# A change to a kernel

A Trainium2 kernel in raw Bass. Each change is traced through the code before it is run; then its result is given, and at the end why.

## The inputs

From the reference program:

~~~python
kernel_name = 'mk_gnn_preln_d2_gnn_r8_f19c20'
~~~

The reference program's inputs, by name, type and shape:

~~~text
x: float32 [6250, 128]
src: int32 [206250]
dst: int32 [206250]
edge_attr_64: float32 [206250, 64]
L0_gnn_W1: float32 [128, 128]
L0_gnn_b1: float32 [128]
L0_gnn_W2: float32 [128, 128]
L0_gnn_b2: float32 [128]
L1_gnn_u: float32 [64, 64]
L1_gnn_w1: float32 [256, 256]
L1_gnn_b1: float32 [256]
L1_gnn_w2: float32 [256, 256]
L1_gnn_b2: float32 [256]
L1_gnn_w3: float32 [256, 128]
L1_gnn_b3: float32 [128]
~~~

## The kernel

This version passes the check below. Parts that the changes do not touch are left out, as marked.

~~~python
from contextlib import ExitStack
import concourse.bass as bass
from concourse import mybir
ALU = mybir.AluOpType
ACT = mybir.ActivationFunctionType
AX = mybir.AxisListType
F32 = mybir.dt.float32
F16 = mybir.dt.float16
I32 = mybir.dt.int32
I16 = mybir.dt.int16
P = 128
N, F = 6250, 128
E = 206250
# ... lines 14 to 45 stand in the diff
            return ctx.enter_context(nc.sbuf_tensor(name, shape, dt))
        def ps(name, shape, ctx):
            return ctx.enter_context(nc.psum_tensor(name, shape, F32))
        def sem(name, ctx=top):
            return ctx.enter_context(nc.semaphore(name))
        def scratch(name, shape, dt):
            return nc.dram_tensor(name, shape, dt, kind="Internal").ap()
# ... lines 53 to 59 stand in the diff
        adj_d = scratch("adj_d", (P, HI, NP), F16)
        agg_d = scratch("agg_d", (EF, NP), F32)
# ... lines 62 to 73 stand in the diff
        class Chain:
            def __init__(self, eng, s):
                self.eng, self.s, self.n = eng, s, 0
            def step(self, ins):
                self.n += 1
                ins.then_inc(self.s, 1)
            def wait(self):
                self.eng.wait_ge(self.s, self.n)
            def link(self, ins):
                self.step(ins)
                self.wait()
# ... lines 85 to 88 left out
        def gate(eng, s, value):
            eng.wait_ge(s, value)
            eng.sem_inc(s_gate, 1)
# ... lines 92 to 118 left out
        with ExitStack() as ph:
            src_i = sb("src_i", [EPR, EPC], I32, ph)
            dst_i = sb("dst_i", [EPR, EPC], I32, ph)
# ... lines 122 to 128 stand in the diff
            heads_i = sb("heads_i", [1, NSR], I16, ph)
            heads = sb("heads", [1, NSR], F32, ph)
            heads_b = sb("heads_b", [P, NSR], F32, ph)
            rows = sb("rows", [P, HI, SR], I16, ph)
            cmp = sb("cmp", [P, 4, SR], F16, ph)
            cnt = sb("cnt", [P, HI], F32, ph)
            cnt2 = sb("cnt2", [P, HI], F32, ph)
            row_i = sb("row_i", [P, HI], I32, ph)
            firstT = sb("firstT", [HI, P], F32, ph)
            nextT = sb("nextT", [HI, P], F32, ph)
# ... lines 139 to 148 stand in the diff
            m, r, w, y = (sb(f"ln1_{n}", [P, HI], F32, ph) for n in "mrwy")
# ... lines 150 to 155 stand in the diff
            s_pads = sem("s_pads", ph)
            s_stored = sem("s_stored", ph)
            s_heads = sem("s_heads", ph)
# ... lines 159 to 162 left out
            s_firstT_p = sem("s_firstT_p", ph)
            s_firstT = sem("s_firstT", ph)
            s_first_d = sem("s_first_d", ph)
# ... lines 166 to 171 stand in the diff
            s_pad = sem("s_pad1", ph)
            s_x = sem("s_x1", ph)
            s_lnvar = sem("s_lnvar", ph)
            s_lnroot = sem("s_lnroot", ph)
            s_heads_f = sem("s_heads_f", ph)
            block = ph.enter_context(nc.Block())
            @block.sync
            def _(sp):
                sp.dma_start(dst_i[:, :], dst.rearrange("(p c) -> p c", p=EPR)).then_inc(s_edges, 16)
                sp.dma_start(src_i[:, :], src.rearrange("(p c) -> p c", p=EPR)).then_inc(s_edges, 16)
                sp.wait_ge(s_pad, 1)
                load_nodes(sp, h, s_x)
                sp.wait_ge(s_codes, 1)
                sp.dma_start(dst_d[0:E].rearrange("(p c) -> p c", p=EPR), dst16[:, :]).then_inc(s_stored, 16)
                sp.wait_ge(s_pads, 2)
                sp.dma_start(dst_d[E:EP].rearrange("(p c) -> p c", p=P), dstpad[:, :]).then_inc(s_stored, 16)
                sp.wait_ge(s_stored, 32)
                with nc.allow_non_contiguous_dma(reason="one element of each row, once"):
                    sp.dma_start(heads_i[:, :], dst_d[0:NSR * SR].rearrange("(a r c) -> a r c", a=1, c=SR)[:, :, 0]
                                 ).then_inc(s_heads, 16)
# ... lines 192 to 212 stand in the diff
                               allow_small_or_imprecise_dtypes=True).then_inc(s_iota, 1)
                nc.gpsimd.iota(tgt[:, :], [[P, HI]], base=0, channel_multiplier=1,
# ... lines 215 to 230 stand in the diff
                    if k % SB == 0:
                        pool.wait_ge(s_rows_i, k // SB + 1)
                    nc.gpsimd.indirect_dma_start(
                        out=rows[:, k, :], out_offset=None,
                        in_=dst_d[0:NSR * SR].rearrange("(r c) -> r c", c=SR),
                        in_offset=bass.IndirectOffsetOnAxis(ap=row_i[:, k:k + 1], axis=0)).then_inc(s_rows[k // SB], 16)
            @block.vector
            def _(dve):
# ... lines 239 to 248 left out
                nc.vector.scalar_tensor_tensor(out=ql[:, :, 0], in0=dst_i[:, :], scalar=float(HI), in1=hi_i[:, :],
                                               op0=ALU.mult, op1=ALU.add).then_inc(s_codes, 1)
# ... lines 251 to 265 left out
                def act_root():
                    ch.link(nc.vector.tensor_copy(w[:, :], m[:, :]))
                    dve.sem_inc(s_lnvar, 1)
# ... lines 269 to 272 left out
                for k in range(HI):
# ... lines 274 to 276 left out
                    ch.step(nc.vector.tensor_scalar(cmp[:, k % 4, :], rows[:, k, :], tgt[:, k:k + 1], None,
                                                    ALU.is_lt, ALU.add, accum_out=cnt2[:, k:k + 1]))
                ch.wait()
                nc.vector.scalar_tensor_tensor(out=cnt[:, :], in0=cnt[:, :], scalar=float(SR), in1=cnt2[:, :],
# ... lines 281 to 296 stand in the diff
                ch.link(nc.vector.tensor_copy(rounds_i[:, :], rnd[:, :]))
                dve.wait_ge(s_root, 1)
                inverse_root(ch, disT[:, :], rootT[:, :], nextT[:, :], tmpT[:, :])
# ... lines 300 to 303 left out
            def _(act):
                act.wait_ge(s_lnvar, 1)
                nc.scalar.activation(r[:, :], m[:, :], ACT.Sqrt).then_inc(s_lnroot, 1)
                act.wait_ge(s_var, 1)
                nc.scalar.activation(rootT[:, :], nextT[:, :], ACT.Sqrt).then_inc(s_root, 1)
            @block.tensor
            def _(pe):
                pe.wait_ge(s_iota, 9)
                pe.wait_ge(s_heads_f, 1)
                nc.tensor.matmul(heads_p[:, 0:NSR], ones[:, :], heads[:, :], start=True, stop=True
# ... lines 314 to 319 stand in the diff
            AU = 7
            rows = sb("arows", [P, AU, AC, EF], F32, ph)
            adst = sb("adst", [P, AU, AC], I16, ph)
            arel = sb("arel", [P, AU, 2, AC], F32, ph)
            hot = sb("ahot", [P, AU, AC, GN], F32, ph)
            agg = sb("agg", [EF, NP], F32, ph)
# ... lines 326 to 328 left out
            want = sb("want", [P, NG], F32, ph)
# ... lines 330 to 352 left out
            block = ph.enter_context(nc.Block())
# ... lines 354 to 356 left out
            def _(pool):
# ... lines 358 to 364 left out
                nc.gpsimd.tensor_scalar(sdis[:, :], dis[:, :], SC1, 0.0, ALU.mult, ALU.add).then_inc(s_sdis, 1)
# ... lines 366 to 371 left out
            def _(act):
                for i, (k, n) in enumerate(BATCH):
                    act.wait_ge(s_turned, i + 1)
                    if i >= 2:
                        act.wait_ge(s_hT[i % 2], 16 * (i // 2))
                    nc.scalar.copy(hT[:, i % 2, 0:n * P], tp[:, 0:n * P]).then_inc(s_kept, 1)
                    act.wait_ge(s_kept, i + 1)
                    act.dma_start(hT_d[:, k * P:(k + n) * P], hT[:, i % 2, 0:n * P]).then_inc(s_hT[i % 2], 16)
                act.wait_ge(s_t, 1)
                nc.scalar.copy(g_hi[:, :, :], t[:, :, :]).then_inc(s_hi, 1)
                for q in range(2):
                    act.wait_ge(s_hT[q], 16 * len(BATCH[q::2]))
            @block.sync
            def _(sp):
                rounds = attr_rounds(sp)
                with sp.Fori(0, rounds) as r:
                    gate(sp, s_off, r + 1)
                    with sp.Fori(0, NG // AU) as i:
                        for k in range(AU):
                            at = sp.value_load(at_i[0:1, bass.ds(AU * i + k, 1)], min_val=0, max_val=E - ASLOTS)
                            sp.wait_ge(s_summed, (r * (NG // AU) + i) * AU + (k + 1))
# ... lines 393 to 398 left out
                sp.wait_ge(s_done, rounds)
# ... lines 400 to 402 left out
            def _(pe):
                rounds = attr_rounds(pe)
                pe.sem_inc(s_summed, AU)
                for i, (k, n) in enumerate(BATCH):
                    if i >= 1:
                        pe.wait_ge(s_kept, i)
                    for c in range(n):
                        ins = nc.tensor.transpose(tp[:, c * P:(c + 1) * P], h[:, k + c, :], ident[:, :])
                    ins.then_inc(s_turned, 1)
                with pe.Fori(0, rounds) as r:
                    with pe.Fori(0, NG // AU) as i:
                        for k in range(AU):
                            pe.wait_ge(s_loaded[k], (r * (NG // AU) + i + 1) * 32)
                            pe.wait_ge(s_hot, (r * (NG // AU) + i) * AU + (k + 1))
                            pe.wait_ge(s_added, (r * (NG // AU) + i) * AU + (k + 1))
                            for c in range(AC):
                                ins = nc.tensor.matmul(agg_p[k][:, :], rows[:, k, c, :], hot[:, k, c, :],
                                                       start=(c == 0), stop=(c == AC - 1))
                            ins.then_inc(s_summed, 1)
            @block.vector
            def _(dve):
# ... lines 424 to 430 stand in the diff
                    nc.vector.tensor_tensor(agg[:, bass.ds(g * GN, GN)], agg[:, bass.ds(g * GN, GN)],
                                            agg_p[k][:, :], ALU.add).then_inc(s_added, 1)
                def hot_group(r, i, k):
                    n = (r * (NG // AU) + i) * AU + k
                    g = AU * i + k
                    dve.wait_ge(s_loaded[k], (r * (NG // AU) + i + 1) * 32)
# ... lines 437 to 440 left out
                    nc.vector.scalar_tensor_tensor(out=arel[:, k, 1, :], in0=adst[:, k, :],
                                                   scalar=gbase[:, bass.ds(g, 1)], in1=arel[:, k, 0, :],
                                                   op0=ALU.add, op1=ALU.add).then_inc(s_dve, 1)
                    dve.wait_ge(s_dve, 2 * n + 3)
                    nc.vector.tensor_tensor(hot[:, k, :, :], iota_n[:, :].unsqueeze(1).to_broadcast([P, AC, GN]),
                                            arel[:, k, 1, :].unsqueeze(2).to_broadcast([P, AC, GN]),
                                            ALU.is_equal).then_inc(s_hot, 1)
                LAG = 3
                with dve.Fori(0, rounds) as r:
# ... lines 450 to 467 left out
                    gate(dve, s_added, (r + 1) * NG + AU)
                    nc.vector.tensor_scalar(want[:, :], want[:, :], float(ASLOTS), None, ALU.add
                                            ).then_inc(s_done, 1)
                    gate(dve, s_done, r + 1)
        operand_ctx.close()
        def load_rounds(eng):
# ... lines 474 to 491 stand in the diff
                evicted = sem(f"evicted{layer}", ph)
                saved = sem(f"saved{layer}", ph)
                dense_done = sem(f"dense_done{layer}", ph)
                taken = sem(f"taken{layer}", ph)
                zeroed = sem(f"zeroed{layer}", ph)
                block = ph.enter_context(nc.Block())
                def either(eng, build):
                    rounds = load_rounds(eng)
                    if layer == 1:
                        build(eng, rounds)
                    else:
                        with eng.If(rounds > 1):
# ... lines 504 to 565 stand in the diff
                        nc.vector.tensor_tensor(
                            total[:, bass.ds(b * BN, BN)], total[:, bass.ds(b * BN, BN)],
                            dense_p[:, bass.ds(b % 2, 1), 0:BN].rearrange("p b n -> p (b n)"), ALU.add
# ... lines 569 to 619 stand in the diff
                    filler = g_hi[:, 0:BN // P + 1, :].rearrange("p h f -> p (h f)")[:, 0:BN]
                    def open_block(r, b):
                        gate(pe, evicted, r * NW + b * (BG * GW) + (BG * GW + 4))
                        gate(pe, taken, r * NB + b + 1)
                        nc.tensor.matmul(bank(b), zeros[:, :], filler, start=True, stop=False)
                    def multiply(b, j, k):
                        part = adj[:, bass.ds(b % 2, 1), bass.ds(j * HG + k, 1), :].rearrange("p b h n -> p (b h n)")
                        for g in (g_hi, g_lo):
                            nc.tensor.matmul(bank(b), g[:, bass.ds(j * HG + k, 1), :].rearrange("p h f -> p (h f)"),
                                             part, start=False, stop=False)
                    def close_block(b):
                        nc.tensor.matmul(bank(b), zeros[:, :], filler, start=False, stop=True
# ... lines 632 to 651 stand in the diff
                                    multiply(NB - 1, j, k)
                            close_block(NB - 1)
                    either(pe, build)
        def first_layer_end(total):
            with ExitStack() as ph:
# ... lines 657 to 661 left out
                mx = sb("mx1", [P, NB], F32, ph)
                m1 = sb("m1", [P, 1], F32, ph)
                sdis = sb("sdis2", [P, HI], F32, ph)
                node = sb("node", [P, HI, F], F32, ph)
# ... lines 666 to 679 left out
                block = ph.enter_context(nc.Block())
                @block.sync
                def _(sp):
                    sp.dma_start(disb[:, :], dis_d.rearrange("(a n) -> a n", a=1).to_broadcast([P, NP])
                                 ).then_inc(s_cur, 16)
                    sp.dma_start(cur[:, :], hT_d).then_inc(s_cur, 16)
                    sp.dma_start(W_sb[:, :], W1).then_inc(s_w, 16)
                    with nc.allow_non_contiguous_dma(reason="a bias, one element per partition"):
                        sp.dma_start(b_sb[:, :], b1.rearrange("(p a) -> p a", a=1)).then_inc(s_w, 16)
                    sp.wait_ge(s_hn, NB)
                    sp.dma_start(h1T_d, hn[:, :]).then_inc(s_out, 16)
                    sp.wait_ge(s_out, 16)
                @block.gpsimd
                def _(pool):
                    pool.wait_ge(s_max, 1)
                    nc.gpsimd.partition_all_reduce(m1[:, :], m1[:, :], P, bass.bass_isa.ReduceOp.max
                                                   ).then_inc(s_all, 1)
                @block.vector
                def _(dve):
# ... lines 699 to 712 left out
                    nc.vector.tensor_reduce(m1[:, :], mx[:, :], AX.X, ALU.max).then_inc(s_max, 1)
# ... lines 714 to 733 left out
                def _(act):
                    act.wait_ge(s_w, 32)
                    for c in range(NB):
                        act.wait_ge(s_lin, c + 1)
                        nc.scalar.activation(hn[:, c * BN:(c + 1) * BN], lin_p[:, c % 2, 0:BN], ACT.Relu,
                                             bias=b_sb[:, 0:1]).then_inc(s_hn, 1)
                    for i, (k, n) in enumerate(BATCH):
                        act.wait_ge(s_node, i + 1)
                        nc.scalar.copy(g_hi[:, k:k + n, :], node[:, k:k + n, :]).then_inc(s_hi, 1)
                @block.tensor
                def _(pe):
# ... lines 745 to 751 left out
                    pe.wait_ge(s_hn, NB)
                    for i, (k, n) in enumerate(BATCH):
                        if i >= 4:
                            pe.wait_ge(s_node, i - 3)
                        for c in range(n):
                            ins = nc.tensor.transpose(tp[:, i % 4, c, :], hn[:, (k + c) * P:(k + c + 1) * P],
                                                      ident[:, :])
                        ins.then_inc(s_turned, 1)
        def second_layer_and_mlp():
# ... lines 761 to 769 left out
            with ExitStack() as ph:
# ... lines 771 to 839 left out
                block = ph.enter_context(nc.Block())
# ... lines 841 to 848 left out
                def _(sp):
# ... lines 850 to 861 left out
                    def program(sp, one_round):
                        def load(i, h, n):
# ... lines 864 to 866 left out
                            if one_round:
                                gate(sp, dense_done, c + 1)
                                sp.dma_start(adj_in[:, h, :, 0:w], adj_d[:, :, cols]).then_inc(adj_ready[h], 16)
# ... lines 870 to 895 left out
                def _(pool):
                    with pool.Fori(0, NC // 2) as i:
                        for h in range(2):
                            c = i * 2 + h
                            gate(pool, y_added, c + 3)
                            pool.dma_start(out[bass.ds(c * CW, CW), :].rearrange("(c p) f -> p c f", p=P),
                                           xt[:, h, :, :]).then_inc(stored[h], 16)
                    pool.wait_ge(y_added, NC + 3)
                    pool.dma_start(out[(HI - 1) * P:N, :], xt[0:TAIL, 0, 0, :]).then_inc(stored[0], 16)
                    for h in range(2):
                        pool.wait_ge(stored[h], 16 * (NC // 2 + 1 - h))
                @block.vector
                def _(dve):
                    dve.sem_inc(y_added, 2)
                    dve.sem_inc(mixed, 2)
                    dve.wait_ge(s_w, 16 * 11)
                    dve.wait_ge(s_uc, 1)
                    nc.vector.tensor_tensor(c1_sb[:, :], c1_sb[:, :], lin_p[:, 0:M1], ALU.add).then_inc(s_c1, 1)
                    def program(dve, one_round):
                        def finish(i, h, n):
                            c = i * 2 + h
                            w = n * P
                            step = [0]
                            def link(ins):
                                step[0] += 1
                                ins.then_inc(s_chain, 1)
                                dve.wait_ge(s_chain, c * CHAIN + step[0])
# ... lines 923 to 944 left out
                            dve.wait_ge(s_chain, c * CHAIN + step[0])
# ... lines 946 to 965 left out
                            dve.sem_inc(s_chain, CHAIN - step[0])
# ... lines 967 to 977 left out
                def _(act):
                    act.wait_ge(s_w, 16 * 11)
                    act.wait_ge(s_c1, 1)
                    def program(act, one_round):
                        def take(i, h, n):
# ... lines 983 to 985 left out
                            nc.scalar.copy(tot[:, h, 0:n * P], dense_p[:, h, 0:n * P]).then_inc(tot_ready, 1)
                        def finish(i, h, n):
# ... lines 988 to 995 left out
                            for k in range(n):
                                ins = nc.scalar.activation(hl[:, k, :], xt[:, h, k, :], ACT.Relu,
                                                           bias=shift[:, k:k + 1], scale=rstd[:, k:k + 1])
                            ins.then_inc(hl_ready, 1)
                            for z, bias, zp_done, z_ready in ((z1, c1_sb, z1p_done, z1_ready),
                                                              (z2, c2_sb, z2p_done, z2_ready)):
                                gate(act, zp_done, c + 1)
                                for q in range(M1):
                                    ins = nc.scalar.activation(z[:, q, 0:w], zz_p[:, q, 0:w], ACT.Identity,
                                                               bias=bias[:, q:q + 1])
                                ins.then_inc(z_ready, 1)
# ... lines 1007 to 1016 left out
                def _(pe):
                    pe.sem_inc(dense_done, 2)
# ... lines 1019 to 1065 left out
                    def multiply(i, h, n, between):
                        c = i * 2 + h
                        pe.wait_ge(adj_ready[h], (i + 1) * 16)
                        if two_before(i):
                            gate(pe, tot_ready, c - 1)
                        for k in range(HI):
                            for g in (g_hi, g_lo):
                                ins = nc.tensor.matmul(dense_p[:, h, 0:n * P], g[:, k, :], adj_in[:, h, k, 0:n * P],
                                                       start=(k == 0 and g is g_hi),
                                                       stop=(k == HI - 1 and g is g_lo))
                            if k % HG == HG - 1 and k // HG < len(between):
                                between[k // HG]()
                        ins.then_inc(dense_done, 1)
# ... lines 1079 to 1099 left out
                def _(sp):
                    with sp.If(load_rounds(sp) > 1):
                        sp.dma_start(total_d, total[:, :]).then_inc(s_total, 16)
                        sp.wait_ge(s_total, 16)
                    with sp.Else():
                        sp.sem_inc(s_gate, 1)
# ... lines 1106 to 1130 left out
~~~

## The check

Each version is built for the chip and then run in the instruction-level simulator with its race detector on. The run must end, and the outputs must be finite and agree with the reference within bounds. A version can fail by a data race, a semaphore race, a deadlock, NaN or inf, wrong values, a read of memory that it has not written, or a refusal by the build. The simulator fills memory that was never written with NaN and refuses most reads of bytes that still belong to an earlier tile.

## Change 1, to the kernel above

~~~diff
--- before.py
+++ after.py
@@ -14,32 +14,39 @@
 HI = -(-N // P)
 NP = HI * P
 TAIL = N - (HI - 1) * P
-WN = 8
+PN = 2
+MV = PN * HI
+WP = 4
+WN = WP * PN
 NW = NP // WN
-WC = 3
-WSLOTS = WC * P
-MV = WN * HI
 GW = 8
+UW = 4
+UP = UW * WP
+GU = GW // UW
 GN = GW * WN
 NG = NW // GW
 BG = 7
 NB = NG // BG
 BN = BG * GN
 HG = HI // BG
+BP = BN // PN
+TP = BP // 2
+NT2 = 2 * NB
 AC = 19
 ASLOTS = AC * P
 EF = 64
 EPR, EPC = 125, 1650
-PADC = 1622
+PADC = 2
 EP = E + P * PADC
 SB = 7
 SR = 512
 NSR = -(-E // SR)
 BIG = 8192.0
+FAR = 1e6
 SC1 = 4096.0
 TOP = 16384.0
 EPS = 1e-5
-ROUNDS = -(-E // WSLOTS) + 1
+ROUNDS = -(-E // P) + 1
 def build(nc, x, src, dst, attr, W1, b1, W2, b2, u, w1, c1, w2, c2, w3, c3, out):
     with ExitStack() as top:
         def sb(name, shape, dt, ctx=top):
@@ -53,7 +60,7 @@
         ql_d = scratch("ql_d", (EP, 2), F32)
         dst_d = scratch("dst_d", (EP,), I16)
         first_d = scratch("first_d", (NP + P,), F32)
-        win_d = scratch("win_d", (NW + WN,), F32)
+        group_d = scratch("group_d", (NG + 2,), F32)
         dis_d = scratch("dis_d", (NP,), F32)
         hT_d = scratch("hT_d", (F, NP), F32)
         h1T_d = scratch("h1T_d", (F, NP), F32)
@@ -62,12 +69,12 @@
         ident = sb("ident", [P, P], F32)
         ones = sb("ones", [1, P], F32)
         dis = sb("dis", [P, HI], F32)
-        winf = sb("winf", [P, NW + WN], F32)
-        win_i = sb("win_i", [1, NW], I32)
+        gstart = sb("gstart", [P, NG + 2], F32)
+        pstart = sb("pstart", [TP, NT2], F32)
+        pcode = sb("pcode", [TP, NT2], F32)
         rounds_i = sb("rounds_i", [1, 2], I32)
         iota_mv = sb("iota_mv", [P, MV], F16)
-        iota_lo = sb("iota_lo", [P, P, WC], F16)
-        wcode = sb("wcode", [P, NW], F32)
+        iota_lo = sb("iota_lo", [P, P], F16)
         g_hi = sb("g_hi", [P, HI, F], F16)
         g_lo = sb("g_lo", [P, HI, F], F16)
         inv = sb("inv", [P, 1], F32)
@@ -122,7 +129,7 @@
             hi_i = sb("hi_i", [EPR, EPC], I32, ph)
             ql = sb("ql", [EPR, EPC, 2], F32, ph)
             dst16 = sb("dst16", [EPR, EPC], I16, ph)
-            qlpad = sb("qlpad", [P, PADC], F32, ph)
+            qlpad = sb("qlpad", [P, PADC * 2], F32, ph)
             dstpad = sb("dstpad", [P, PADC], I16, ph)
             rel = sb("rel", [P, P], F32, ph)
             tgt = sb("tgt", [P, HI], F32, ph)
@@ -139,10 +146,11 @@
             disT = sb("disT", [HI, P], F32, ph)
             rootT = sb("rootT", [HI, P], F32, ph)
             tmpT = sb("tmpT", [HI, P], F32, ph)
-            winT = sb("winT", [HI, P // WN], F32, ph)
+            groupT = sb("groupT", [HI, P // GN], F32, ph)
+            pairT = sb("pairT", [HI, P // PN], F32, ph)
+            mxT = sb("mxT", [HI, 1], F32, ph)
             endc = sb("endc", [1, P], F32, ph)
             cap = sb("cap", [1, 2, ROUNDS], F32, ph)
-            len_w = sb("len_w", [1, NW], F32, ph)
             len_g = sb("len_g", [1, NG], F32, ph)
             mx = sb("mx", [1, 2], F32, ph)
             rnd = sb("rnd", [1, 2], F32, ph)
@@ -150,6 +158,7 @@
             heads_p = ps("heads_p", [P, 512], ph)
             firstT_p = ps("firstT_p", [HI, P], ph)
             dis_p = ps("dis_p", [P, HI], ph)
+            mx_p = ps("mx_p", [1, HI], ph)
             s_edges = sem("s_edges", ph)
             s_iota = sem("s_iota", ph)
             s_codes = sem("s_codes", ph)
@@ -166,6 +175,8 @@
             s_next = sem("s_next", ph)
             s_root = sem("s_root", ph)
             s_var = sem("s_var", ph)
+            s_mxT = sem("s_mxT", ph)
+            s_mx_p = sem("s_mx_p", ph)
             s_disT = sem("s_disT", ph)
             s_dis_p = sem("s_dis_p", ph)
             s_dve = sem("s_dve", ph)
@@ -192,21 +203,23 @@
                 sp.wait_ge(s_codes, 2)
                 sp.dma_start(ql_d[0:E, :].rearrange("(p c) t -> p (c t)", p=EPR),
                              ql[:, :, :].rearrange("p c t -> p (c t)")).then_inc(s_stored, 16)
-                for half in range(2):
-                    sp.dma_start(ql_d[E:EP, :].rearrange("(q p c) t -> q p (c t)", q=2, p=P)[half],
-                                 qlpad[:, :]).then_inc(s_stored, 16)
+                sp.dma_start(ql_d[E:EP, :].rearrange("(p c) t -> p (c t)", p=P), qlpad[:, :]).then_inc(s_stored, 16)
                 sp.wait_ge(s_firstT, 1)
                 sp.dma_start(first_d[0:NP].rearrange("(p c) -> p c", p=HI), firstT[:, :]).then_inc(s_first_d, 16)
                 sp.dma_start(first_d[NP:NP + P].rearrange("(a c) -> a c", a=1), endc[:, :]).then_inc(s_first_d, 16)
-                sp.dma_start(win_d[0:NW].rearrange("(p c) -> p c", p=HI), winT[:, :]).then_inc(s_first_d, 16)
-                sp.dma_start(win_d[NW:NW + WN].rearrange("(a c) -> a c", a=1), endc[:, 0:WN]).then_inc(s_first_d, 16)
+                sp.dma_start(group_d[0:NG].rearrange("(p c) -> p c", p=HI), groupT[:, :]).then_inc(s_first_d, 16)
+                sp.dma_start(group_d[NG:NG + 2].rearrange("(a c) -> a c", a=1), endc[:, 0:2]).then_inc(s_first_d, 16)
                 sp.wait_ge(s_first_d, 64)
                 sp.dma_start(nextT[:, :], first_d[1:NP + 1].rearrange("(p c) -> p c", p=HI)).then_inc(s_next, 16)
-                sp.dma_start(winf[:, :], win_d.rearrange("(a c) -> a c", a=1).to_broadcast([P, NW + WN])
+                sp.dma_start(gstart[:, :], group_d.rearrange("(a c) -> a c", a=1).to_broadcast([P, NG + 2])
                              ).then_inc(s_next, 16)
+                with nc.allow_non_contiguous_dma(reason="every other node's first edge, once"):
+                    sp.dma_start(pstart[:, :], first_d[0:NP].rearrange("(b p t) -> p b t", p=TP, t=PN)[:, :, 0]
+                                 ).then_inc(s_next, 16)
                 sp.wait_ge(s_disT, 1)
                 sp.dma_start(dis_d.rearrange("(p c) -> p c", p=HI), rootT[:, :]).then_inc(s_stored, 16)
-                sp.wait_ge(s_stored, 96)
+                sp.wait_ge(s_next, 48)
+                sp.wait_ge(s_stored, 80)
             @block.gpsimd
             def _(pool):
                 nc.gpsimd.iota(rel[:, :], [[1, P]], base=0, channel_multiplier=-1,
@@ -215,16 +228,16 @@
                                allow_small_or_imprecise_dtypes=True).then_inc(s_iota, 1)
                 nc.gpsimd.iota(iota_mv[:, :], [[1, MV]], base=0, channel_multiplier=0,
                                allow_small_or_imprecise_dtypes=True).then_inc(s_iota, 1)
-                nc.gpsimd.iota(iota_lo[:, :, :], [[1, P], [0, WC]], base=0, channel_multiplier=0,
+                nc.gpsimd.iota(iota_lo[:, :], [[1, P]], base=0, channel_multiplier=0,
                                allow_small_or_imprecise_dtypes=True).then_inc(s_iota, 1)
                 nc.gpsimd.memset(ones[:, :], 1.0).then_inc(s_iota, 1)
                 nc.gpsimd.memset(dstpad[:, :], int(BIG)).then_inc(s_pads, 1)
-                nc.gpsimd.memset(qlpad[:, :], -1.0).then_inc(s_pads, 1)
-                nc.gpsimd.iota(cap[:, 0, :], [[WSLOTS, ROUNDS]], base=0, channel_multiplier=0,
+                nc.gpsimd.memset(qlpad[:, :], FAR).then_inc(s_pads, 1)
+                nc.gpsimd.iota(cap[:, 0, :], [[P, ROUNDS]], base=0, channel_multiplier=0,
                                allow_small_or_imprecise_dtypes=True).then_inc(s_iota, 1)
                 nc.gpsimd.iota(cap[:, 1, :], [[ASLOTS, ROUNDS]], base=0, channel_multiplier=0,
                                allow_small_or_imprecise_dtypes=True).then_inc(s_iota, 1)
-                nc.gpsimd.iota(wcode[:, :], [[MV, NW]], base=0, channel_multiplier=0,
+                nc.gpsimd.iota(pcode[:, :], [[MV * TP, NT2]], base=0, channel_multiplier=MV,
                                allow_small_or_imprecise_dtypes=True).then_inc(s_iota, 1)
                 nc.gpsimd.memset(endc[:, :], float(E)).then_inc(s_iota, 1)
                 for k in range(HI):
@@ -281,16 +294,16 @@
                                                op0=ALU.mult, op1=ALU.add).then_inc(s_first, 1)
                 dve.wait_ge(s_firstT_p, 1)
                 ch.link(nc.vector.tensor_copy(firstT[:, :], firstT_p[:, :]))
-                nc.vector.tensor_copy(winT[:, :], firstT[:, 0:P:WN]).then_inc(s_firstT, 1)
-                dve.wait_ge(s_next, 32)
+                nc.vector.tensor_copy(groupT[:, :], firstT[:, 0:P:GN]).then_inc(s_firstT, 1)
+                dve.wait_ge(s_next, 48)
+                ch.link(nc.vector.tensor_tensor(pairT[:, :], nextT[:, PN - 1:P:PN], firstT[:, 0:P:PN], ALU.subtract))
+                nc.vector.tensor_reduce(mxT[:, :], pairT[:, :], AX.X, ALU.max).then_inc(s_mxT, 1)
                 ch.link(nc.vector.tensor_tensor(nextT[:, :], nextT[:, :], firstT[:, :], ALU.subtract))
                 nc.vector.tensor_scalar(nextT[:, :], nextT[:, :], 1.0, 1.0, ALU.add, ALU.max).then_inc(s_var, 1)
-                nc.vector.tensor_copy(win_i[:, :], winf[0:1, 0:NW])
-                ch.step(nc.vector.tensor_tensor(len_w[:, :], winf[0:1, 1:NW + 1], winf[0:1, 0:NW], ALU.subtract))
-                ch.link(nc.vector.tensor_tensor(len_g[:, :], winf[0:1, GW:NW + GW:GW], winf[0:1, 0:NW:GW],
-                                                ALU.subtract))
-                ch.step(nc.vector.tensor_reduce(mx[:, 0:1], len_w[:, :], AX.X, ALU.max))
-                ch.link(nc.vector.tensor_reduce(mx[:, 1:2], len_g[:, :], AX.X, ALU.max))
+                ch.link(nc.vector.tensor_tensor(len_g[:, :], gstart[0:1, 1:NG + 1], gstart[0:1, 0:NG], ALU.subtract))
+                ch.step(nc.vector.tensor_reduce(mx[:, 1:2], len_g[:, :], AX.X, ALU.max))
+                dve.wait_ge(s_mx_p, 1)
+                ch.link(nc.vector.tensor_reduce(mx[:, 0:1], mx_p[:, :], AX.X, ALU.max))
                 for k in range(2):
                     ch.link(nc.vector.tensor_scalar(cap[:, k, :], cap[:, k, :], mx[:, k:k + 1], None, ALU.is_lt,
                                                     ALU.add, accum_out=rnd[:, k:k + 1]))
@@ -314,6 +327,8 @@
                                  ).then_inc(s_heads_p, 1)
                 pe.wait_ge(s_first, 1)
                 nc.tensor.transpose(firstT_p[:, :], cnt[:, :], ident[:, :]).then_inc(s_firstT_p, 1)
+                pe.wait_ge(s_mxT, 1)
+                nc.tensor.transpose(mx_p[:, :], mxT[:, :], ident[0:HI, 0:HI]).then_inc(s_mx_p, 1)
                 pe.wait_ge(s_disT, 1)
                 nc.tensor.transpose(dis_p[:, :], rootT[:, :], ident[0:HI, 0:HI]).then_inc(s_dis_p, 1)
         with ExitStack() as ph:
@@ -424,7 +439,7 @@
                 ch = Chain(dve, s_dve)
                 dve.sem_inc(s_added, AU)
                 dve.wait_ge(s_const, 4)
-                ch.link(nc.vector.tensor_copy(want[:, :], winf[:, 0:NW:GW]))
+                ch.link(nc.vector.tensor_copy(want[:, :], gstart[:, 0:NG]))
                 rounds = attr_rounds(dve)
                 def add_group(n, g, k):
                     dve.wait_ge(s_summed, n + (AU + 1))
@@ -474,18 +489,22 @@
             return eng.value_load(rounds_i[0:1, 0:1], min_val=1, max_val=ROUNDS)
         def aggregate(layer, total):
             with ExitStack() as ph:
-                RING = BG
-                slots = sb(f"slots{layer}", [P, RING, GW, WC, 2], F32, ph)
-                code = sb(f"code{layer}", [P, RING, GW, WC], F32, ph)
-                lo = sb(f"lo{layer}", [P, RING, GW, WC], F16, ph)
-                mv = sb(f"mv{layer}", [P, GW, WC, MV], F16, ph)
-                st = sb(f"st{layer}", [P, GW, P, WC], F16, ph)
+                start = sb(f"start{layer}", [TP, NT2], F32, ph)
+                start_i = sb(f"start_i{layer}", [TP, 2, 2], I32, ph)
+                ql = sb(f"ql{layer}", [TP, 2, 2, P, 2], F32, ph)
+                code = sb(f"code{layer}", [P, 2, 2, BP, 2], F16, ph)
+                mv = sb(f"mv{layer}", [P, GU, UP, MV], F16, ph)
+                st = sb(f"st{layer}", [P, GU, UP, P], F16, ph)
                 adj = sb(f"adj{layer}", [P, 2, HI, BN], F16, ph)
                 zeros = sb(f"zeros{layer}", [P, P], F16, ph)
                 win_p = ps(f"win_p{layer}", [P, 4, 512], ph)
                 dense_p = ps(f"dense_p{layer}", [P, 2, 512], ph)
-                s_slots = [sem(f"s_slots{layer}_{h}", ph) for h in range(2)]
-                slots_ready = sem(f"slots_ready{layer}", ph)
+                code_p = ps(f"code_p{layer}", [P, 2, 2, TP], ph)
+                fetched = [sem(f"fetched{layer}_{h}", ph) for h in range(2)]
+                s_start = sem(f"s_start{layer}", ph)
+                indices = sem(f"indices{layer}", ph)
+                relative = sem(f"relative{layer}", ph)
+                turned = sem(f"turned{layer}", ph)
                 codes_ready = sem(f"codes_ready{layer}", ph)
                 hot_ready = sem(f"hot_ready{layer}", ph)
                 built = sem(f"built{layer}", ph)
@@ -504,62 +523,58 @@
                             build(eng, rounds)
                         with eng.Else():
                             eng.sem_inc(s_gate, 1)
-                @block.sync
-                def _(sp):
-                    def build(sp, rounds):
-                        sp.sem_inc(s_slots[1], 16)
-                        with sp.Fori(0, rounds) as r:
-                            with sp.Fori(0, NG // 2) as i:
-                                for h in range(2):
-                                    g = 2 * i + h
-                                    _, at = nc.values_load_multi_w_load_instructions(
-                                        win_i[0:1, bass.ds(g * GW, GW)], engines=(sp.engine,), min_val=0, max_val=E)
-                                    sp.wait_ge(codes_ready, (r * NG + g) * 2 + 2)
-                                    for k in range(GW):
-                                        sp.dma_start(
-                                            slots[:, bass.ds(g % RING, 1), k, :, :].rearrange("p a c t -> p (a c t)"),
-                                            ql_d[bass.ds(at[k] + r * WSLOTS, WSLOTS), :]
-                                            .rearrange("(p c) t -> p (c t)", p=P)).then_inc(s_slots[h], 16)
-                                    gate(sp, s_slots[1 - h],
-                                         (r * (NG // 2) + i) * (16 * GW) + (16 if h == 0 else 16 * GW))
-                                    sp.sem_inc(slots_ready, 1)
-                        gate(sp, s_slots[1], rounds * (NG // 2 * 16 * GW) + 16)
-                        sp.sem_inc(slots_ready, 1)
-                    either(sp, build)
                 @block.gpsimd
                 def _(pool):
                     nc.gpsimd.memset(zeros[:, :], 0.0).then_inc(zeroed, 1)
+                    def fetch(r, i, h):
+                        gate(pool, turned, r * NB + i * 2 + (h + 1))
+                        nc.gpsimd.tensor_copy(start_i[:, h, :], start[:, bass.ds(i * 4 + 2 * h, 2)]
+                                              ).then_inc(indices, 1)
+                        gate(pool, indices, r * NB + i * 2 + (h + 1))
+                        for k in range(2):
+                            nc.gpsimd.indirect_dma_start(
+                                out=ql[:, h, k, :, :].rearrange("p s t -> p (s t)"), out_offset=None, in_=ql_d,
+                                in_offset=bass.IndirectOffsetOnAxis(
+                                    ap=start_i[:, h, k:k + 1], axis=0)).then_inc(fetched[h], 16)
+                    def subtract(r, i, h):
+                        gate(pool, fetched[h], r * (NB // 2 * 32) + i * 32 + 32)
+                        nc.gpsimd.tensor_tensor(
+                            ql[:, h, :, :, 0], ql[:, h, :, :, 0],
+                            pcode[:, bass.ds(i * 4 + 2 * h, 2)].unsqueeze(2).to_broadcast([TP, 2, P]), ALU.subtract
+                        ).then_inc(relative, 1)
                     def build(pool, rounds):
-                        pool.sem_inc(codes_ready, 2 * RING)
+                        nc.gpsimd.tensor_copy(start[:, :], pstart[:, :]).then_inc(s_start, 1)
                         with pool.Fori(0, rounds) as r:
-                            with pool.Fori(0, NG) as g:
-                                gate(pool, slots_ready, r * NG + g + 2)
-                                gate(pool, hot_ready, (r * NG + g) * GW + GW)
-                                nc.gpsimd.tensor_tensor(
-                                    code[:, bass.ds(g % RING, 1), :, :].rearrange("p a w c -> p (a w) c"),
-                                    slots[:, bass.ds(g % RING, 1), :, :, 0].rearrange("p a w c -> p (a w) c"),
-                                    wcode[:, bass.ds(g * GW, GW)].unsqueeze(2).to_broadcast([P, GW, WC]),
-                                    ALU.subtract).then_inc(codes_ready, 1)
-                                nc.gpsimd.tensor_copy(
-                                    lo[:, bass.ds(g % RING, 1), :, :].rearrange("p a w c -> p (a w) c"),
-                                    slots[:, bass.ds(g % RING, 1), :, :, 1].rearrange("p a w c -> p (a w) c")
-                                ).then_inc(codes_ready, 1)
+                            gate(pool, s_start, r + 1)
+                            fetch(r, 0, 0)
+                            with pool.Fori(0, NB // 2 - 1) as i:
+                                fetch(r, i, 1)
+                                subtract(r, i, 0)
+                                fetch(r, i + 1, 0)
+                                subtract(r, i, 1)
+                            fetch(r, NB // 2 - 1, 1)
+                            for h in range(2):
+                                subtract(r, NB // 2 - 1, h)
+                            nc.gpsimd.tensor_scalar(start[:, :], start[:, :], float(P), float(E), ALU.add, ALU.min
+                                                    ).then_inc(s_start, 1)
                     either(pool, build)
                 @block.vector
                 def _(dve):
                     nc.vector.memset(total[:, :], 0.0).then_inc(zeroed, 1)
                     gate(dve, zeroed, 2)
-                    def group(r, g):
-                        n = r * NW + g * GW
-                        gate(dve, codes_ready, (r * NG + g) * 2 + (2 * RING + 2))
-                        for k in range(GW):
-                            dve.wait_ge(built, n + (k + 1))
-                            nc.vector.tensor_tensor(
-                                st[:, k, :, :], iota_lo[:, :, :],
-                                lo[:, bass.ds(g % RING, 1), k, :].to_broadcast([P, P, WC]), ALU.is_equal)
-                            for c in range(WC):
-                                ins = nc.vector.tensor_scalar(mv[:, k, c, :], iota_mv[:, :],
-                                                              code[:, bass.ds(g % RING, 1), k, c], None, ALU.is_equal)
+                    def group(r, b, j):
+                        n = r * NW + b * (BG * GW) + j * GW
+                        gate(dve, codes_ready, r * NB + b + 2)
+                        for u in range(GU):
+                            pairs = bass.ds(j * (GU * UP) + u * UP, UP)
+                            dve.wait_ge(built, n + (u + 1) * UW)
+                            for hot, iota, t, width in ((st, iota_lo, 1, P), (mv, iota_mv, 0, MV)):
+                                ins = nc.vector.tensor_tensor(
+                                    hot[:, u, :, :].rearrange("p w (n t) -> p w n t", t=2),
+                                    iota[:, :].rearrange("p (n t) -> p n t", t=2).unsqueeze(1)
+                                    .to_broadcast([P, UP, width // 2, 2]),
+                                    code[:, bass.ds(b % 2, 1), t, pairs, :].rearrange("p a w t -> p (a w) t")
+                                    .unsqueeze(2).to_broadcast([P, UP, width // 2, 2]), ALU.is_equal)
                             ins.then_inc(hot_ready, 1)
                     def add_block(r, b):
                         dve.wait_ge(dense_done, r * NB + b + 2)
@@ -569,51 +584,77 @@
                         ).then_inc(taken, 1)
                     def build(dve, rounds):
                         dve.sem_inc(taken, 2)
-                        dve.sem_inc(hot_ready, RING * GW)
                         with dve.Fori(0, rounds) as r:
-                            with dve.Fori(0, 2 * BG) as g:
-                                group(r, g)
+                            with dve.Fori(0, 2) as b:
+                                with dve.Fori(0, BG) as j:
+                                    group(r, b, j)
                             with dve.Fori(2, NB) as b:
-                                group(r, b * BG)
+                                group(r, b, 0)
                                 add_block(r, b - 2)
                                 with dve.Fori(1, BG) as j:
-                                    group(r, b * BG + j)
+                                    group(r, b, j)
                             add_block(r, NB - 2)
                             add_block(r, NB - 1)
                     either(dve, build)
                 @block.scalar
                 def _(act):
+                    def take_codes(r, b):
+                        gate(act, turned, r * NB + b + 3)
+                        gate(act, hot_ready, (r * NB + b) * (BG * GU) + 1)
+                        nc.scalar.copy(
+                            code[:, bass.ds(b % 2, 1), :, :, :].rearrange("p a t w d -> p (a t w) d"),
+                            code_p[:, :, :, :].rearrange("p t k w -> p (t k w)").unsqueeze(2)
+                            .to_broadcast([P, 2 * BP, 2])).then_inc(codes_ready, 1)
+                    def evict_block(r, b):
+                        with act.Fori(0, BG) as j:
+                            for k in range(GW):
+                                gate(act, built, r * NW + b * (BG * GW) + j * GW + (GW + k + 1))
+                                nc.scalar.copy(
+                                    adj[:, bass.ds(b % 2, 1), :, bass.ds(j * GN + k * WN, WN)]
+                                    .rearrange("p b h d -> p d (b h)"),
+                                    win_p[:, k % 4, 0:WP * MV].rearrange("p (d h) -> p d h", d=WN)
+                                ).then_inc(evicted, 1)
+                        if layer == 1:
+                            gate(act, saved, (r * NB + b) * 16 + 16)
+                            gate(act, evicted, r * NW + b * (BG * GW) + (BG * GW + 4))
+                            act.dma_start(adj_d[:, :, bass.ds(b * BN, BN)],
+                                          adj[:, bass.ds(b % 2, 1), :, :].rearrange("p b h n -> p (b h) n")
+                                          ).then_inc(saved, 16)
                     def build(act, rounds):
                         act.sem_inc(evicted, 4)
                         act.sem_inc(saved, 16)
+                        act.sem_inc(hot_ready, 2 * BG * GU)
+                        act.sem_inc(codes_ready, 1)
                         with act.Fori(0, rounds) as r:
-                            with act.Fori(0, NB) as b:
-                                with act.Fori(0, BG) as j:
-                                    for k in range(GW):
-                                        gate(act, built, r * NW + b * (BG * GW) + j * GW + (GW + k + 1))
-                                        nc.scalar.copy(
-                                            adj[:, bass.ds(b % 2, 1), :, bass.ds(j * GN + k * WN, WN)]
-                                            .rearrange("p b h d -> p d (b h)"),
-                                            win_p[:, k % 4, 0:MV].rearrange("p (d h) -> p d h", d=WN)
-                                        ).then_inc(evicted, 1)
-                                if layer == 1:
-                                    gate(act, saved, (r * NB + b) * 16 + 16)
-                                    gate(act, evicted, r * NW + b * (BG * GW) + (BG * GW + 4))
-                                    act.dma_start(adj_d[:, :, bass.ds(b * BN, BN)],
-                                                  adj[:, bass.ds(b % 2, 1), :, :].rearrange("p b h n -> p (b h) n")
-                                                  ).then_inc(saved, 16)
+                            take_codes(r, 0)
+                            with act.Fori(0, NB - 1) as b:
+                                take_codes(r, b + 1)
+                                evict_block(r, b)
+                            evict_block(r, NB - 1)
                         if layer == 1:
                             gate(act, saved, rounds * (NB * 16) + 16)
                     either(act, build)
                 @block.tensor
                 def _(pe):
+                    def turn_codes(r, b):
+                        gate(pe, relative, r * NB + b + 1)
+                        gate(pe, codes_ready, r * NB + b + 1)
+                        for k in range(2):
+                            for t in range(2):
+                                ins = nc.tensor.transpose(
+                                    code_p[:, t, k, :],
+                                    ql[:, bass.ds(b % 2, 1), k, :, t].rearrange("p a s -> p (a s)"),
+                                    ident[0:TP, 0:TP])
+                        ins.then_inc(turned, 1)
                     def build_window(r, i, k):
                         n = r * NW + i * GW + (k + 1)
-                        pe.wait_ge(hot_ready, n + RING * GW)
+                        if k % UW == 0:
+                            pe.wait_ge(hot_ready, (r * NG + i) * GU + (k // UW + 1 + 2 * BG * GU))
                         pe.wait_ge(evicted, n)
-                        for c in range(WC):
-                            ins = nc.tensor.matmul(win_p[:, k % 4, 0:MV], st[:, k, :, c], mv[:, k, c, :],
-                                                   start=(c == 0), stop=(c == WC - 1))
+                        for c in range(WP):
+                            pair = k % UW * WP + c
+                            ins = nc.tensor.matmul(win_p[:, k % 4, c * MV:(c + 1) * MV], st[:, k // UW, pair, :],
+                                                   mv[:, k // UW, pair, :], start=True, stop=True)
                         ins.then_inc(built, 1)
                     def bank(b):
                         return dense_p[:, bass.ds(b % 2, 1), 0:BN].rearrange("p b n -> p (b n)")
@@ -632,20 +673,27 @@
                                          ).then_inc(dense_done, 1)
                     def build(pe, rounds):
                         pe.sem_inc(built, GW)
+                        pe.sem_inc(turned, 2)
                         pe.sem_inc(dense_done, 1)
                         gate(pe, zeroed, 2)
+                        def build_and_multiply(r, b):
+                            open_block(r, b - 1)
+                            with pe.Fori(0, BG) as j:
+                                for k in range(GW):
+                                    build_window(r, b * BG + j, k)
+                                    if k < HG:
+                                        multiply(b - 1, j, k)
+                            close_block(b - 1)
                         with pe.Fori(0, rounds) as r:
+                            turn_codes(r, 0)
+                            turn_codes(r, 1)
                             with pe.Fori(0, BG) as j:
                                 for k in range(GW):
                                     build_window(r, j, k)
-                            with pe.Fori(1, NB) as b:
-                                open_block(r, b - 1)
-                                with pe.Fori(0, BG) as j:
-                                    for k in range(GW):
-                                        build_window(r, b * BG + j, k)
-                                        if k < HG:
-                                            multiply(b - 1, j, k)
-                                close_block(b - 1)
+                            with pe.Fori(1, NB - 1) as b:
+                                turn_codes(r, b + 1)
+                                build_and_multiply(r, b)
+                            build_and_multiply(r, NB - 1)
                             open_block(r, NB - 1)
                             with pe.Fori(0, BG) as j:
                                 for k in range(HG):
~~~

### Trace

1. Hunks in order.
- Constants: PN=2, MV=98, WP=4, WN=8, NW=784, UW=4, UP=16, GU=2, BP=224, TP=112, NT2=28, PADC=2, EP=206506, FAR=1e6, ROUNDS=1613.
- Scratch and top buffers: `group_d`, `gstart`, `pstart`, `pcode` replace the `win` set and `wcode`; `iota_lo` loses WC.
- Phase one: `qlpad`, `groupT`, `pairT`, `mxT`, `mx_p`, `s_mxT`, `s_mx_p`; SP, Pool, DVE and PE bodies.
- Attribute phase: `want` comes from `gstart`.
- `aggregate`: `start`, `start_i`, `ql`, `code` (F16), `mv`, `st`, `code_p`; semaphores `fetched`, `s_start`, `indices`, `relative`, `turned`. The sync block goes, and Pool, DVE, ACT and PE are rewritten.

2. Phase one stores. `s_stored` receives dst, dst pad, ql, ql pad and dis: five times 16, and `sp.wait_ge(s_stored, 80)` matches. `s_first_d` gets four DMAs (64) and `s_next` three (48). `group_d` holds 98 group starts plus two copies of E. `pstart` reads `(b p t)` with 28*112*2 = 6272, so column b, partition p is pair 112b+p. `first_d` is complete by the wait for 64.

3. `s_iota` count: rel, tgt, iota_mv, iota_lo, ones, two caps, pcode and endc make 9. The wait for 9 holds.

4. Rounds. `pairT` is `nextT[:, 1:128:2] - firstT[:, 0:128:2]`, linked, then reduced to `mxT` [49,1]. PE transposes it to `mx_p` [1,49] after `s_mxT`. DVE waits `s_mx_p`, and PE reaches `s_disT` only afterwards; `s_disT` is not needed by anything before that point in the printed DVE lines. No cycle. `nextT` is overwritten after the `pairT` link. `rnd` counts multiples of 128 below the largest pair, so every edge is covered.

5. Pool fetch. With b=2i+h, `gate(pool, turned, r * NB + i * 2 + (h + 1))` needs 14r+b+1. PE starts `turned` at 2, so block b-2 has been turned before `ql[h]` is overwritten. For b=2 the wait is 3, met by turn 0. `start_i[h]` was last read by DMAs whose 32 counts `subtract` awaited. `fetched[h]` per round is 7*32 = 224, which is the multiplier used. Two DMAs share one semaphore, but only their full total is awaited, as the Trainium skill's DMA page requires. The largest index is E: rows 206250 to 206377 lie below 206506. The row width of 2 against an output row of 256 rests on the builder's indirect form, which no printed line decides.

6. Pool subtract. `pcode` is 98*(112*col+p), at most 307,230, exact in F32. Results for a pair's own edges are 0 to 97. `relative` rises once per block, and PE gates on 14r+b+1.

7. Is `code_p` safe? It takes 448 F32, or 1792 bytes: one bank. PE gates `codes_ready` at 14r+b+1; with ACT's initial 1, block b-1 has been copied. ACT gates `turned` at 14r+b+3, so block b is complete, and matmuls complete in order. Each of the four transposes has its own columns and none accumulates.

8. Does ACT overwrite `code[b%2]` too soon? The gate is `hot_ready, (r * NB + b) * (BG * GU) + 1`. With 28 initial counts, b=2 waits for 29: one unit of block 0, while all 14 are needed. But `take_codes(r, b + 1)` follows `evict_block(r, b - 1)` on ACT. That eviction waits on `built` for every window of the block, and PE raised `built` after waiting for those hots. Block 0 is therefore entirely consumed before `take_codes(2)`. At the round boundary, block 13 is evicted before `take_codes(r+1, 0)`. The suspicion closes.

9. Semaphore mixing. ACT adds 28 to `hot_ready` and DVE adds the rest. DVE's first hot needs `codes_ready` at 2, raised by an ACT copy after that addition, so the order is fixed. `turned` and `built` are raised by PE alone; `codes_ready` by ACT alone.

10. Hot buffers. DVE waits `built >= n + (u+1)*4`; with 8 initial counts the previous group's unit u is done. PE waits `(r*NG+i)*2 + k//4 + 29`, the matching unit. For the last group, i=97 and k=4: 194+30=224, and 28+196=224. Equal.

11. Deadlock. Pool: fetch 0, fetch 1, subtract 0, fetch 2 (needs turn 0), subtract 1. PE: turn 0, turn 1 (needs subtract 1 and take 0), build block 0. ACT: take 0, take 1, evict 0. At PE b=1, turn 2 needs take 1, which ACT does before evict 0. At b=12, turn 13 needs take 12, which follows evict 10; those windows are built. The final `build_and_multiply(r, 13)` turns nothing. No cycle.

12. Windows. One window holds four matmuls into columns 98c to 98c+97, 392 F32 in one bank, each with `start=True`. A later `start` clears bits, not data, and no matmul accumulates onto those columns; the PSUM page states this. Eviction reads `(d h)` with d=8, h=49, which is 4*(2*49). Consistent.

13. Operands. `tensor_tensor` has three free dimensions, [16, 64, 2] or [16, 49, 2], and three patterns; the Trainium skill's name for that layout gives three 3-D patterns. All are F16 in SBUF. `st` is 8192 bytes and `mv` 6272, less than before in total, so space is not at issue.

14. Is every value written to F16 `code` representable? `code` is F16 and filled by `nc.scalar.copy` from F32 PSUM. `qlpad` is now `FAR` = 1e6 in both fields. Nodes from 6250 on exist only as padding; pairs 3125 to 3135 should start at E if they own no edges, and they then read only pad rows. The pair just before them reads beyond E too: pair 3124 holds about 66 edges of its 128 slots. So block 13 of round 0 carries lo = 1e6 and relative code of at least 1e6-307,230 = 692,770. The F16 maximum is 65504.

15. Does anything clamp these first? Subtract is F32 and the transpose writes F32, so both pass the values finite. The copy has no clamp, so its F16 result overflows to infinity. The earlier code kept `code` in F32 and padded with -1.0, so this is new. Numerically the infinity is harmless: `is_equal` against 0 to 127 gives 0 and no NaN follows, so outputs could stay right. Whether the check stops at an infinity in an intermediate tile is not shown in a line; its list of failures includes inf without limiting it to outputs. The Trainium skill does not say whether ScalarE saturates on conversion.

16. Weighing. Ordering and counts close everywhere traced. The riskiest access, reuse of `code[b%2]`, closes through `evict_block`. The one concrete irregularity is the F16 overflow of pad values at block 13, met on every schedule in the first layer. A residual risk is the wide indirect read. The forecast is that infinity in `code` is reported, with a pass close behind if intermediate infinities are tolerated.

Verdict before the run: it produces NaN or inf (chance of passing: 44 in 100).

### Result

The version was refused by the build.

~~~text
AssertionError: a register-held lhsT / LDWEIGHTS address is not supported with float32 operands
  line 702, in _: either(pe, build)
  line 520, in either: build(eng, rounds)
  line 694, in build: turn_codes(r, b + 1)
  line 644, in turn_codes: ins = nc.tensor.transpose(
~~~

## Trying a fix

The build refuses a float32 stationary operand whose address is held in a register. The trace names `turn_codes(r, b + 1)` at line 694 and the `nc.tensor.transpose(` at line 644. There `b` comes from `pe.Fori(1, NB - 1)`, and the transposed data is `ql[:, bass.ds(b % 2, 1), k, :, t]`. `ql` is F32, so the half chosen at run time sets a register-held address. The calls for blocks 0 and 1 pass Python integers. `multiply` also indexes its stationary tile by register, but `g_hi` and `g_lo` are F16, and the kernel before the change passed with that. The change's new slice is at fault. A repair can make the half a build-time constant. Unrolling this loop by two does so without another F32 tile or copy, and matches Pool's existing use of `h`.

~~~diff
--- before.py
+++ after.py
@@ -637,5 +637,5 @@
                 @block.tensor
                 def _(pe):
-                    def turn_codes(r, b):
+                    def turn_codes(r, b, h):
                         gate(pe, relative, r * NB + b + 1)
                         gate(pe, codes_ready, r * NB + b + 1)
@@ -644,5 +644,5 @@
                                 ins = nc.tensor.transpose(
                                     code_p[:, t, k, :],
-                                    ql[:, bass.ds(b % 2, 1), k, :, t].rearrange("p a s -> p (a s)"),
+                                    ql[:, h, k, :, t],
                                     ident[0:TP, 0:TP])
                         ins.then_inc(turned, 1)
@@ -686,12 +686,13 @@
                             close_block(b - 1)
                         with pe.Fori(0, rounds) as r:
-                            turn_codes(r, 0)
-                            turn_codes(r, 1)
+                            turn_codes(r, 0, 0)
+                            turn_codes(r, 1, 1)
                             with pe.Fori(0, BG) as j:
                                 for k in range(GW):
                                     build_window(r, j, k)
-                            with pe.Fori(1, NB - 1) as b:
-                                turn_codes(r, b + 1)
-                                build_and_multiply(r, b)
+                            with pe.Fori(0, NB // 2 - 1) as i:
+                                for h in range(2):
+                                    turn_codes(r, i * 2 + (h + 2), h)
+                                    build_and_multiply(r, i * 2 + (h + 1))
                             build_and_multiply(r, NB - 1)
                             open_block(r, NB - 1)
~~~

Six iterations with two halves turn blocks 2 to 13 and build blocks 1 to 12, in the old order. Block 2i+2+h has parity h, so each transpose reads the half that Pool filled, now at a fixed address. Semaphore totals are unchanged. The PE body is longer. Remaining risks are the 256-element indirect read from rows of two, F16 infinities from the pads, and later build refusals that this one hid. Order and counts close, so a pass is more likely than not. Chance of passing: 74 in 100.

The patched version produced NaN or inf.

~~~text
NonfiniteError: code1 has 187392 nonfinite elements, 71.484375%
~~~

### A second try, on top of the first

The first fault is gone: the patched transposes build. A second fault, which steps 14 and 15 of the trace foresaw, now shows. The message's 187392 elements at 71.484375% imply 262144, which is 128 partitions times UP * P = 2048: the broadcast read of `code` beside `st`. Dividing 187392 by the 128 repeats gives 1464 slots. Pairs 3120 to 3135 form the last unit; 3125 to 3135 hold 11 * 128 = 1408 pads, and the other 56 fit pair 3124. `nc.gpsimd.memset(qlpad[:, :], FAR)` puts 1e6 in both fields, and the F16 `code` cannot hold it. Subtracting `pcode` leaves at least 692,770 in the first field, and a pad small enough for F16 in the second field would leave about -240,000 or lower in the first, so a smaller pad alone cannot serve both. A clamp on Pool after the subtraction, before the transpose, bounds pads and distant real edges alike.

~~~diff
--- before.py
+++ after.py
@@ -543,4 +543,9 @@
                             pcode[:, bass.ds(i * 4 + 2 * h, 2)].unsqueeze(2).to_broadcast([TP, 2, P]), ALU.subtract
                         ).then_inc(relative, 1)
+                        gate(pool, relative, (r * NB + i * 2) * 2 + (2 * h + 1))
+                        nc.gpsimd.tensor_scalar(
+                            ql[:, h, :, :, :].rearrange("p k s t -> p (k s t)"),
+                            ql[:, h, :, :, :].rearrange("p k s t -> p (k s t)"),
+                            0.0, BIG, ALU.add, ALU.min).then_inc(relative, 1)
                     def build(pool, rounds):
                         nc.gpsimd.tensor_copy(start[:, :], pstart[:, :]).then_inc(s_start, 1)
@@ -638,5 +643,5 @@
                 def _(pe):
                     def turn_codes(r, b, h):
-                        gate(pe, relative, r * NB + b + 1)
+                        gate(pe, relative, (r * NB + b) * 2 + 2)
                         gate(pe, codes_ready, r * NB + b + 1)
                         for k in range(2):
~~~

Pads become 8192 in both fields, exact in F16 and outside 0 to 127, so they match no iota entry. Relative codes 0 to 97 and lo values pass unchanged; larger real codes stay far above 97 after rounding. `relative` rises twice per block, both times on Pool, and PE waits for the second. The gate orders the clamp behind the subtraction. The remaining risk is a later fault in the windows or the second layer, which the stopped run never reached. Chance of passing: 82 in 100.

The patched version passed the check.

The pass confirms both repairs together: the transpose address is fixed at build time, and pads reach F16 `code` as 8192. Nothing ran on a chip, and the clamp was not tested without the unrolling. The patch cures both faults for the check and keeps the design. The PE loop stays a runtime loop of six iterations, each with two blocks in its body, and Pool gains one pass with its wait per block. "larger real codes stay far above 97" is false: the next pair's codes start at 98, which F16 holds exactly. That the stopped run "never reached" the windows is false too: it stopped at the last unit of the first layer's block 13, and DVE's waits on `built` mean that windows of the earlier blocks had been built by then.

## Why change 1 failed

The rule that decides the refusal comes from the build's message: a stationary operand at a register-held address may not be float32. Before the change, the printed float32 transposes of `cnt[:, :]` and `rootT[:, :]` took no loop register in their address.

The second rule comes from the second run: the check also stops at an infinity read from an intermediate tile, even where `is_equal` would merely have returned 0. Before the change `code` was F32 and the pads were -1.0, so every value stayed finite.

On a chip. The build refuses this version, so no program exists and nothing reaches a chip.

The trace in hindsight. Step 13, headed operands, checked only the DVE `tensor_tensor`. Step 7 took up the four transposes but looked at columns, banks and accumulation, not at the address of `ql[:, bass.ds(b % 2, 1), k, :, t]`. The code showed a new combination: `F32` data, on the stationary side, indexed by a `Fori` variable, while the existing register-indexed stationary operand in `multiply` was F16.

Steps 14 to 16 rested the forecast on infinity in F16 `code`. The build was refused first, so the verdict was wrong for the version as it stood. Step 16's "The one concrete irregularity is the F16 overflow" was false, since the float32 stationary address in `turn_codes` was another. The run after the first try bore steps 14 and 15 out: the overflow was there, at block 13, and the check stopped at it. Step 15 had left open whether an intermediate infinity counts; it does. The counts recounted in steps 5, 8 and 10 hold.

To carry over. When a change adds a TensorE transpose or matmul, check the stationary operand's dtype together with whether its index is a Python number or a register, a loop's or any other: this build refuses a register-held lhsT address with float32 operands. When it narrows a tile to F16, check every value that reaches the tile against 65504, the pads after their arithmetic included, since this check stops at an infinity read from an intermediate tile.
